# A change to a kernel

A Trainium2 kernel in Tile. Each change is traced through the code before it is run; then its result is given, and at the end why.

## The inputs

The reference program's inputs, by name, type and shape:

~~~text
x: float32 [16, 128, 96, 96]
L0_conv_ln1_w: float32 [128]
L0_conv_ln1_b: float32 [128]
L0_conv_wq: float32 [128, 128]
L0_conv_wk: float32 [128, 128]
L0_conv_wv: float32 [128, 128]
L0_conv_wp: float32 [128, 128]
L0_conv_ln2_w: float32 [128]
L0_conv_ln2_b: float32 [128]
L0_conv_w_in: float32 [512, 128, 1, 1]
L0_conv_w_dw: float32 [512, 1, 3, 3]
L0_conv_w_out: float32 [128, 512, 1, 1]
~~~

## The kernel

This version passes the check below. Parts that the changes do not touch are left out, as marked.

~~~python
import heapq
from contextlib import ExitStack
import concourse.bass as bass
import concourse.tile as tile
from concourse import mybir
from concourse.masks import make_block_diagonal, make_identity
from concourse._compat import with_exitstack
F32 = mybir.dt.float32
AF = mybir.ActivationFunctionType
ALU = mybir.AluOpType
AX = mybir.AxisListType
PSUM = bass.MemoryType.PSUM
HEADS = 8
EPS = 1e-5
UR = 4
BR = 12
PE_CHUNK = 3
# ... lines 18 to 24 stand in the diff
FIRST_TAP, THIRD_TAP = 7, 1
TOP_FIRST, TOP_THIRD = 7, 8
END_FIRST, END_THIRD = 1, 0
THIRDS = ((0, 1, (0,)), (1, 1, (0,)), (2, 1, (0,)), (3, 1, (0,)))
POOL_THIRDS = ()
FOURTHS = ()
# ... lines 31 to 33 left out
QT = 4
QB = 1
H_BANKS = 4
TR_BANKS = 0
BK_BANKS = 0
ACC_BANKS = 3
X1_BUFS = 2
XB_BUFS = 5
PR_BUFS = 7
H3_BUFS = 8
ZT_BUFS = 7
IN_TURN = ("zT", "tr", "h3", "pr", "xb", "x1")
AT = dict(
    load_w=8.85, weights=-1115.55, zeros=-3007.1, load_a=9.15, forth_a=-13.45, stats_a=342.05, variance_a=451.45,
# ... lines 48 to 50 left out
    hidden=418.25, kept=-261.05, products=719.4, add_last=374.1, tap=4.75, add_first=-2841.6, gelu=934.15,
    conv=420.9, conv_gelu=4.6, out=422.4, add=-1132.95, store=144.25, mix_0=441.5, residual_0=6.4, mixed_0=991.85,
    add_x_0=3457.3, gram_0=-32.2, forth_a_0=1643.1, forth_b_0=-7.6, stats_a_0=-369.9, stats_b_0=511.45,
    scaled_a_0=-2763, copied_a=-1171.4, copied_b=-1171.6, copied_a_0=4, copied_b_0=906.8, scaled_b_0=451.9,
    back_a_0=-31.55, back_b_0=260.7, place_a_0=995.05, place_b_0=577.35, shift_b_0=22.8, late=-369.55,
)
RANK = dict(tap=-1415.25, products=337.1, forth_a=-1411.95, forth_b=-1558.5, conv_gelu=-1485.55, mix=-1412.45)
STEP = dict(scaled=0.3, hidden=0.1, products=0.5, tap=0.166, conv=1.6, conv_tap=0.03, out=0.8, out_part=0.05)
# ... lines 59 to 73 stand in the diff
        place.turn = turn
        return place
class Plan:
    def __init__(self, **pools):
        self.free = {p: list(range(n)) for p, n in pools.items()}
        self.slot = {}
        self.ops, self.writer, self.readers, self.users = [], {}, {}, {}
        self.dma = 0.0
        self.two = self.held = self.lost = 0.0
    def op(self, engine, ns, place, work, reads, writes, result, own=None, dma=0, two=False):
        k = len(self.ops)
        needs = {}
        for t in reads:
            if t in self.writer:
                needs[self.writer[t]] = True
        for t in writes:
            if t in self.writer:
                needs[self.writer[t]] = True
            for r in self.readers.get(t, ()):
                needs[r] = True
        for t in reads:
            self.readers.setdefault(t, []).append(k)
        new = []
        for t in writes:
            self.writer[t], self.readers[t] = k, []
            if t[0] in self.free and t[:2] not in self.users and t[:2] not in new:
                new.append(t[:2])
        for t in {t[:2]: None for t in (*reads, *writes)}:
            if t[0] in self.free:
                self.users.setdefault(t, []).append(k)
                needs[self.users[t][0]] = True
        needs.pop(k, None)
        self.ops.append((engine, ns, place, work, list(needs), new, result, own or result, dma, two))
    def order(self):
# ... lines 108 to 142 left out
        def dispatch(engine, time):
# ... lines 144 to 161 left out
            ns, result, own = o[1], o[6], o[7]
# ... lines 163 to 165 left out
            elif engine == "POOL":
                rest = max(0, self.two - time)
                ns, result, own = rest + ns, rest + result, rest + own
                if o[9]:
                    self.held = time + ns
            if o[9] and engine == "DVE":
                rest = max(0, self.held - time)
                ns, result, own = rest + ns, rest + result, rest + own
# ... lines 174 to 187 left out
        while events:
            time, _, kind, what = heapq.heappop(events)
# ... lines 190 to 229 left out
):
    nc = tc.nc
    B, C, H, W = x.shape
    P = 128
    HID = w_in.shape[0]
    NCH = HID // P
    NB, NU, UPB = H // BR, H // UR, BR // UR
    UT = UR * W
    TPU = UT // P
    TPB = BR * W // P
    NTOK = H * W
    WP = W + 1
# ... lines 242 to 245 left out
    const = ctx.enter_context(tc.tile_pool(name="const", bufs=1))
    xpool = ctx.enter_context(tc.tile_pool(name="xpool", bufs=XB_BUFS))
    x1pool = ctx.enter_context(tc.tile_pool(name="x1pool", bufs=X1_BUFS))
# ... lines 249 to 256 left out
    acc = acc_banks[:, : BR * W].rearrange("p (r w) -> p r w", w=W)
    all_acc = [("acc", k) for k in range(ACC_BANKS)]
    ident = const.tile([P, P], F32, name="ident")
    make_identity(nc, ident)
    centre = const.tile([P, P], F32, name="centre")
    nc.vector.tensor_scalar(centre, ident, -1.0 / C, None, ALU.add)
    blocks = const.tile([P, P], F32, name="blocks")
    make_block_diagonal(nc, blocks, D)
    ones = const.tile([P, 1], F32, name="ones")
    nc.gpsimd.memset(ones, 1.0)
    mhalf = const.tile([P, QB * QT], F32, name="mhalf")
    nc.gpsimd.memset(mhalf, -0.5)
    def column(v, name):
        t = const.tile([P, 1], F32, name=name)
        nc.scalar.dma_start(out=t, in_=v.rearrange("(c o) -> c o", o=1))
        return t
    w1, b1 = column(ln1_w, "w1"), column(ln1_b, "b1")
    w2, b2 = column(ln2_w, "w2"), column(ln2_b, "b2")
    wv_sb = const.tile([P, P], F32, name="wv_sb")
    nc.scalar.dma_start(out=wv_sb, in_=wv)
    dw = const.tile([P, NCH, 9], F32, name="dw")
# ... lines 278 to 283 stand in the diff
    wvb = const.tile([P, 1], F32, name="wvb")
    ccol = const.tile([P, 2, 2], F32, name="ccol")
    ncq = const.tile([1, P], F32, name="ncq")
    wqkT = const.tile([P, 2 * P], F32, name="wqkT")
    cqk = const.tile([1, 2 * P], F32, name="cqk")
    wpT = const.tile([P, P], F32, name="wpT")
    winT = const.tile([P, NCH, P], F32, name="winT")
    woutT = const.tile([P, NCH, P], F32, name="woutT")
    comp = const.tile([P, 9, P], F32, name="comp")
    pad = ctx.enter_context(tc.tile_pool(name="pad", bufs=1))
    xn = pad.tile([P, (RING + 2) * WP + 2], F32, name="xn")
# ... lines 295 to 297 left out
    h1p = ctx.enter_context(tc.tile_pool(name="h1p", bufs=1))
    h1s = [h1p.tile([P, (BR + 2) * WP + 2], F32, name=f"h1_{n}") for n in range(NCH)]
    merged = h1p.tile([P, BR, W], F32, name="merged")
    pr_bufs = [h1p.tile([P, BR, W], F32, name=f"pr_{k}") for k in range(PR_BUFS)]
    h3_bufs = [h1p.tile([P, BR, W], F32, name=f"h3_{k}") for k in range(H3_BUFS)]
# ... lines 303 to 311 stand in the diff
        return (i * H + r) % RING
    def interior(i, u):
        return window(xn, ring_of(i, u * UR) + 1, UR, 1)
    def z_unit(i, u):
        return ("z", ring_of(i, u * UR) // UR)
    def flat(t):
        return t.rearrange("p r w -> p (r w)")
    def rows(t):
        return t.rearrange("p (r w) -> p r w", w=W)
    def x_unit(of, i, u):
        b, s = divmod(u, UPB)
        return of[i, b][:, s * UT : (s + 1) * UT]
    grams, mats, h3s, staged = {}, {}, {}, {}
    plan = Plan(
        tr=TR_BANKS, bk=BK_BANKS, h=H_BANKS, g=1, batch=4, zT=ZT_BUFS, x1=X1_BUFS, xb=XB_BUFS, pr=PR_BUFS, h3=H3_BUFS
    )
    op = plan.op
    def at(kind, place, i=1):
        return Place(place + AT[kind if i else kind + "_0"], RANK.get(kind, 0))
    def bank(key, n=4 * P):
        return banks[plan.slot["h", key]][:, :n]
    def z_units(r0, r1):
        return [("z", u) for u in range((r0 + UR - 1) // UR - 1, (r1 - 2) // UR + 1)]
    def t_mm(n):
        return 2 * max(111, 0.849 * n)
    def t_dve(n):
        return 100 + 1.067 * n if n > 2 * UT else 67 + 1.05 * n
    def t_act(n, scalars=0):
        return 105 + 93 * scalars + 0.832 * n
    def t_copy(n):
        return 50 + 0.832 * n if n > 256 else 84 + 0.832 * n
    def pe(ns, p, f, r, w):
        op("PE", ns, p, f, r, w, ns + 200 + SLACK, ns)
    def dve(ns, p, f, r, w, two=False, own=120):
        op("DVE", ns, p, f, r, w, ns + 120 + SLACK, ns + own, two=two)
# ... lines 347 to 365 stand in the diff
        def loads():
            a, b = (flat(h3_bufs[plan.slot["h3", ("weights", k)]]) for k in range(2))
            v["win"] = a[:, :HID].rearrange("p (n c) -> p n c", c=P)
            v["wout"], v["wp"] = a[:, HID : 2 * HID], a[:, 2 * HID : 2 * HID + P]
            v["wqk"], v["wqkT"] = b[:, : 2 * P], b[:, 2 * P : 4 * P]
            v["wt"] = b[:, 4 * P : 8 * P].rearrange("p (t c) -> p t c", c=P)
# ... lines 372 to 377 left out
        def transposed(kind, parts, kept, gives):
            key = ("weights", next(names))
            h = ("h", key)
            d = {}
            def forth():
                d["pt"] = bank(key)
                for k, part in enumerate(parts()):
                    nc.tensor.transpose(d["pt"][:, k * P : (k + 1) * P], part, ident)
            pe(440, at(kind, p), forth, mine, [h])
            dve(700, at(kind, p), lambda: kept(d["pt"]), [h], [("w", g) for g in gives] + mine[1:])
        def keep_qkp(pt):
            nc.vector.tensor_copy(v["wqkT"], pt[:, : 2 * P])
            nc.vector.tensor_scalar(wqkT, pt[:, : 2 * P], w1, None, ALU.mult)
            nc.vector.tensor_copy(wpT, pt[:, 2 * P : 3 * P])
            nc.vector.tensor_copy(v["wvT"], pt[:, 3 * P :])
            nc.vector.tensor_scalar(v["w1centre"], centre, w1, None, ALU.mult)
        def centred():
            pc = v["pc2"] = bank(("weights", "centred"))
            nc.tensor.matmul(pc[:, : 2 * P], lhsT=centre, rhs=wqkT, start=True, stop=True)
            nc.tensor.matmul(pc[:, 2 * P : 3 * P], lhsT=v["wvT"], rhs=v["w1centre"], start=True, stop=True)
            nc.tensor.matmul(pc[:, 3 * P : 3 * P + 1], lhsT=v["wvT"], rhs=b1, start=True, stop=True)
            for z in range(2):
                to = pc[:, 3 * P + 1 + z : 3 * P + 2 + z]
                nc.tensor.matmul(to, lhsT=v["wqkT"][:, z * P : (z + 1) * P], rhs=b1, start=True, stop=True)
        def keep_centred():
# ... lines 403 to 406 left out
            nc.vector.tensor_scalar(ccol[:, 0, :], c, 2.0, None, ALU.mult)
            nc.vector.scalar_tensor_tensor(ccol[:, 1, :], c, NTOK / 2.0, ccol[:, 0, :], ALU.mult, ALU.mult)
            nc.vector.tensor_scalar(ncq, cqk[:, :P], float(NTOK), None, ALU.mult)
        def biases():
            v["pc"] = bank(("weights", "biases"))[:1, : 2 * P]
            nc.tensor.matmul(v["pc"], lhsT=b1, rhs=v["wqkT"], start=True, stop=True)
        def comp_parts(ts):
            for t in ts:
# ... lines 415 to 426 stand in the diff
            nc.vector.tensor_tensor(unit, unit, wu, ALU.max)
            nc.vector.tensor_scalar(unit, unit, UNIT_MIN, 3 * UNIT_MIN, ALU.is_lt, ALU.mult)
            nc.vector.tensor_add(unit, unit, wu)
# ... lines 430 to 441 stand in the diff
        pe(440, at("weights", p), biases, [("w", "qk"), mine[1]], [("h", ("weights", "biases"))])
        dve(400, at("weights", p), lambda: nc.vector.tensor_copy(cqk, v["pc"]), [("h", ("weights", "biases"))], [("w", "qk")])
        pc = ("h", ("weights", "centred"))
        pe(1000, at("weights", p), centred, [("w", "qk"), mine[1]], [pc])
        dve(800, at("weights", p), keep_centred, [pc], [("w", "qk")])
        dve(700, at("late", p), unit_parts, [mine[0], ("w", "in")], [mine[1]])
# ... lines 448 to 455 stand in the diff
            lambda pt: nc.vector.tensor_copy(woutT.rearrange("p n c -> p (n c)"), pt), ["out"],
        )
        for t0 in (0, 4, 8):
            ts = range(t0, min(t0 + 4, 9))
            dve(170 * len(ts), at("late", p), lambda ts=ts: comp_parts(ts), [mine[0]], [mine[1]])
            transposed(
            "late",
                lambda ts=ts: [v["wt"][:, t % 4, :] for t in ts],
                lambda pt, ts=ts: nc.vector.tensor_scalar(
# ... lines 465 to 470 stand in the diff
    def x_band(i, b):
        return xv[i, :, b * BR * W : (b + 1) * BR * W]
    def load(p, i, b):
        key = x_key(i, b, False)
        def go():
            pool, of = (xpool, xbs) if key == "xb" else (x1pool, x1s)
            of[i, b] = pool.tile([P, BR * W], F32, tag="x", name=f"x_{i}_{b}")
            nc.sync.dma_start(out=of[i, b], in_=x_band(i, b))
        move(p, go, [], [(key, (i, b), s) for s in range(UPB)], T_MOVE, 0 if i or b else T_START)
    def norm(i, second, place_of):
        name = f"{'b' if second else 'a'}{i}"
        ab = "_b" if second else "_a"
        zTs = {}
        def xtok(u):
            return (x_key(i, u // UPB, second), (i, u // UPB), u % UPB)
        def x2(s, u):
# ... lines 487 to 489 left out
            def mix():
                pm = d["pm"] = bank((name, u), UT)
                nc.tensor.matmul(rows(pm), lhsT=mats[i][0], rhs=interior(i, u), start=True, stop=True)
                if (i, b) not in xbs:
                    xbs[i, b] = xpool.tile([P, BR * W], F32, tag="x", name=f"x2_{i}_{b}")
            def residual():
                xt = x_unit(xbs, i, u)
# ... lines 497 to 503 left out
            if loaded:
                pe(t_mm(UT), at("mix", s, i), mix, [*ins, xtok(u)], [pm])
                dve(t_dve(UT), at("residual", s, i), residual, [pm], [xtok(u)])
                return
            pe(t_mm(UT), at("mix", s, i), mix, ins, [pm, xtok(u)])
            act(t_act(UT, 1) - 43, at("mixed", s, i), mixed, [pm], [xtok(u)])
            if u % UPB == UPB - 1:
                xb = [xtok(b * UPB + k) for k in range(UPB)]
                add(at("add_x", s, i), add_x, [], xb)
        def pixels(s, m):
            d = {}
            qs = range(m * QB, (m + 1) * QB)
            early = i == 0 and (not second or m < EARLY)
            key_ = "h" if not TR_BANKS else "tr"
            def tr_of(q):
                return ("acc", q % ACC_BANKS) if early else (key_, (name, q, "tr"))
            by_dve = QT // 2 if early else 0
            apart = i == 0 and not second
            def forth(q):
                if early:
                    of = acc_banks[:, q % ACC_BANKS * 4 * P : (q % ACC_BANKS + 1) * 4 * P]
                else:
                    of = bank((name, q, "tr")) if key_ == "h" else trs_[plan.slot["tr", (name, q, "tr")]]
                d["pT", q] = of.rearrange("p (t c) -> p t c", c=P)
# ... lines 528 to 539 stand in the diff
                h, k = divmod(2 * j, QT)
                nc.vector.bn_stats(d["st"][:, j, :], zT(qs[h])[:, k : k + 2, :P].rearrange("p t c -> p c t"))
            def variance():
                d["mv"] = d["st"].rearrange("p j (t v) -> p (j t) v", v=3)
                ve = d["ve"] = small.tile([P, QB * QT], F32, tag="ve", name=f"ve_{name}_{m}")
                nc.gpsimd.tensor_scalar(ve, d["mv"][:, :, 2], 1.0 / C, EPS, ALU.mult, ALU.add)
            def power():
                rstd = d["rstd"] = small.tile([P, QB * QT], F32, tag="rstd", name=f"rstd_{name}_{m}")
                nc.gpsimd.tensor_tensor(rstd, d["ve"], mhalf, ALU.pow)
            def zT(q):
# ... lines 550 to 555 left out
                t = flat(h3_bufs[plan.slot["h3", ("zT", q // 2)]])
                for k in two:
                    zTs[k] = t[:, k % 2 * QT * (P + 1) : (k % 2 + 1) * QT * (P + 1)].rearrange("p (t c) -> p t c", c=P + 1)
                    nc.gpsimd.memset(zTs[k][:, :, P:], 1.0)
                return zTs[q]
            def copied(q):
                nc.scalar.copy(zT(q)[:, :, :P], d["pT", q])
            def scaled(engine, q, ks):
                z = zT(q)[:, ks[0] : ks[-1] + 1, :P]
                t = (q - qs[0]) * QT
                rstd = d["rstd"][:, t + ks[0] : t + ks[-1] + 1]
                engine.tensor_tensor(z, z, rstd.unsqueeze(2).to_broadcast([P, len(ks), P]), ALU.mult)
            def gram(q):
                if q == 0:
                    grams[i] = p_g.tile([P, 4 * P], F32, tag="g", name=f"g_{i}")
                for k in range(QT):
                    zt = zTs[q][:, k, :]
                    nc.tensor.matmul(
                        grams[i][:, : P + 1], lhsT=zt[:, :P], rhs=zt,
                        start=(q == 0 and k == 0), stop=(q == NU * TPU // QT - 1 and k == QT - 1),
                    )
            trs, bt = [tr_of(q) for q in qs], ("batch", (name, m))
            for q, tr in zip(qs, trs):
                units = {t // TPU: None for t in range(q * QT, (q + 1) * QT)}
                zt = zt_of(q)
                both = [(*zt, j) for j in range(2)]
# ... lines 582 to 588 stand in the diff
            pool(T_SMALL, at("variance" + ab, s), variance, [], [bt])
            pool(T_POWER, at("power" + ab, s), power, [], [bt])
            for h, q in enumerate(qs):
                zt, sh = zt_of(q), s + STEP["scaled"] * h
                if by_dve:
                    dve(by_dve * 150 + 60, at("scaled" + ab, sh, i), lambda q=q: scaled(nc.vector, q, range(by_dve)), [bt], [(*zt, 0)], True)
                pool((QT - by_dve) * T_SCALED + 100, at("scaled" + ab, sh, i), lambda q=q: scaled(nc.gpsimd, q, range(by_dve, QT)), [bt], [(*zt, 1)] if by_dve else [(*zt, 0), (*zt, 1)], True)
                if not second:
                    pe(QT * 228, at("gram", sh, i), lambda q=q: gram(q), [(*zt, 0), (*zt, 1), ("w", "ones")], [("g", i)])
        def zt_of(q):
            return ("h3", ("zT", q // 2), q % 2) if i == 0 and not second else ("zT", (name, q))
        def channels(s, u):
            d = {}
            def back():
                d["pB"] = bks[plan.slot["bk", (name, u)]][:, :UT] if BK_BANKS else bank((name, u, "back"), UT)
                for j in range(TPU):
# ... lines 605 to 617 stand in the diff
                copies.append((RING + 1, 0, RING // UR))
            if second and r == RING - UR and u < NU - 1:
                copies.append((0, UR - 1, -1))
# ... lines 621 to 629 stand in the diff
            for u in range(NU):
                x2(place_of(u * TPU), u)
        u = 0
        for m in range(NU * TPU // (QB * QT)):
            pixels(place_of(m * QB * QT), m)
            while u < NU and (u + 1) * TPU <= (m + 1) * QB * QT:
                channels(place_of(u * TPU), u)
                u += 1
    def attention(s, i):
        places_of = dict(kq="ma", em="ma", y="ma", gs="mb", e="mb", a="mb")
        columns = dict(ps_u=0, ps_r=256, ps_c=256, ps_n=384, ps_kq=0, ps_qk=128, ps_y=256, ps_m=0, ps_d=384)
        v = {}
        apart = i == 0
        mine = [("h", ("attention", i)) if apart else ("g", i), ("m", i)]
        def sb(shape, tag, pool=att):
            v[tag] = pool.tile(shape, F32, tag=places_of.get(tag, tag), name=f"{tag}_{i}")
            return v[tag]
        def ps(shape, tag):
            c = columns[tag]
            v[tag] = (bank(("attention", i)) if apart else grams[i])[: shape[0], c : c + shape[1]]
            return v[tag]
        def step(engine, ns, also=(), reads=(), writes=mine):
            def add(f):
                op(engine, ns, s, f, [("w", "qk"), *reads], [*writes, *also], ns + 200 + SLACK)
            return add
        wide = [("x1", ("attention", i), k) for k in range(2)]
        @step("ACT", 200, [("g", i)])
# ... lines 657 to 663 stand in the diff
            v["ps_k"] = ps([1, 2 * P], "ps_r")[:, P:]
            nc.tensor.matmul(v["ps_k"], lhsT=v["s"], rhs=wqkT[:, P:], start=True, stop=True)
        @step("DVE", 210, wide, mine, [])
        def _():
            t = v["wide"] = x1pool.tile([P, BR * W], F32, tag="x", name=f"wide_{i}")
            v["prod"], v["uk"], v["sk"], v["sqn"] = (
                t[:, : 2 * P], t[:, 2 * P : 3 * P], t[:1, 3 * P : 4 * P], t[:1, 4 * P : 5 * P]
            )
            nc.vector.tensor_add(v["sqn"], v["ps_r"][:, :P], ncq)
        @step("ACT", 300, wide[1:], mine, [])
        def _():
            nc.scalar.copy(v["uk"], v["ps_u"][:, P:])
            nc.scalar.copy(v["sk"], v["ps_k"])
# ... lines 677 to 683 stand in the diff
                zs = slice(z * P, (z + 1) * P)
                nc.tensor.matmul(pc[:, z : z + 1], lhsT=wqkT[:, zs], rhs=v["s"], start=True, stop=True)
                nc.tensor.matmul(pn[:, z : z + 1], lhsT=v["prod"][:, zs], rhs=ones, start=True, stop=True)
            kq = ps([P, P], "ps_kq")
# ... lines 688 to 694 stand in the diff
            nc.vector.tensor_add(n2, n2, ccol[:, 1, :])
            nc.vector.tensor_add(n2, v["ps_n"], n2)
            nc.vector.tensor_scalar(n2, n2, 1e-24, None, ALU.max)
        @step("POOL", 700)
        def _():
            nc.gpsimd.tensor_tensor(sb([P, 2], "rn"), v["n2"], mhalf[:, :2], ALU.pow)
        @step("DVE", 300)
        def _():
            nc.vector.tensor_scalar(sb([P, 1], "rq"), v["rn"][:, 0:1], float(D) ** -0.5, None, ALU.mult)
            nc.vector.tensor_scalar(sb([P, P], "kq"), v["ps_kq"], v["rn"][:, 1:2], None, ALU.mult)
        @step("PE", 110)
        def _():
            nc.tensor.transpose(ps([P, P], "ps_qk"), v["kq"], ident)
# ... lines 708 to 714 stand in the diff
            nc.vector.tensor_reduce(sb([P, 1], "den"), em, AX.X, ALU.add)
            nc.vector.reciprocal(sb([P, 1], "rden"), v["den"])
            nc.vector.tensor_scalar(sb([P, P], "a"), em, v["rden"], None, ALU.mult)
        @step("PE", 220)
        def _():
            nc.tensor.matmul(ps([P, P], "ps_y"), lhsT=v["a"], rhs=wpT, start=True, stop=True)
        @step("ACT", 160)
        def _():
            nc.scalar.copy(sb([P, P], "y"), v["ps_y"])
        @step("PE", 300)
        def _():
            nc.tensor.matmul(ps([P, P], "ps_m"), lhsT=wv_sb, rhs=v["y"], start=True, stop=True)
            nc.tensor.matmul(ps([P, 1], "ps_d"), lhsT=v["y"], rhs=wvb, start=True, stop=True)
        @step("ACT", 250)
        def _():
# ... lines 730 to 735 stand in the diff
        return h3s[g, n]
    def conv_job(j, g, n):
        i, b = divmod(g, NB)
        r0 = ring_of(i, b * BR)
        d = {}
        jn = (g, n)
        from_halo = b > 0 and (n != PE_CHUNK or not by_pe(g - 1))
        to_halo = b < NB - 1 and (n != PE_CHUNK or not by_pe(g + 1))
        h1_ = h1s[n]
        step = 4 if from_halo else 5
        row0 = 2 if from_halo else 0 if b else 1
        row1 = BR + 2 if b < NB - 1 else BR + 1
        chunks = [(k, min(k + step, row1)) for k in range(row0, row1, step)]
        def halo():
            nc.scalar.copy(window(h1_, 0, 2, 1), window(h1_, BR, 2, 1))
        def hidden(r, e):
            ph = d["ph", r] = bank((jn, r), (e - r) * W)
            nc.tensor.matmul(
                rows(ph), lhsT=winT[:, n, :], rhs=window(xn, r0 + r, e - r, 1), start=True, stop=True
            )
        def kept(r, e):
            nc.scalar.copy(window(h1_, r, e - r, 1), rows(d.pop(("ph", r))))
        def shifted(t):
            dy, dx = divmod(t, 3)
            return window(h1_, dy, BR, dx)
        def product(t):
            to = d["pr", t] = pr_bufs[plan.slot["pr", (jn, t)]]
            if t == by_pool:
                nc.gpsimd.tensor_scalar(to, shifted(t), ratio[:, n, t : t + 1], 1.0, ALU.mult, ALU.mult)
            else:
                nc.scalar.activation(to, shifted(t), AF.Copy, scale=ratio[:, n, t : t + 1])
        def merge():
            nc.gpsimd.tensor_tensor(merged, d["pr", dma_taps[0]], shifted(UNIT), ALU.add)
        def merge_too():
            nc.gpsimd.tensor_tensor(merged, merged, d["pr", dma_taps[3]], ALU.add)
        def tap(t):
            if t in (left[0], left[-1]):
                to = h3_of(g, n) if t == left[-1] else acc
# ... lines 774 to 794 stand in the diff
            (TOP_FIRST, TOP_THIRD, TOP_LAST) if b == 0
            else (END_FIRST, END_THIRD, END_LAST) if b == NB - 1 else (FIRST_TAP, THIRD_TAP, LAST_TAP)
        )
        dma_taps = () if last else (*DMA_TAPS, also) if third else DMA_TAPS
        if len(dma_taps) == 3 and 0 < b < NB - 1 and any(n == c and g % of in gs for c, of, gs in FOURTHS):
            dma_taps = (*dma_taps, FOURTH_TAP)
        by_pool = dma_taps[0] if third and any(n == c and g % of in gs for c, of, gs in POOL_THIRDS) else None
        left = [ahead, *(t for t in range(9) if t not in (ahead, UNIT, behind, *dma_taps)), behind]
        h1 = [("h1", n, k) for k in range(4)]
        h3 = [("h3", jn, s) for s in range(UPB)]
        for k, (r, e) in enumerate(chunks):
            ph = ("h", (jn, r))
            jk, zs = j + STEP["hidden"] * k, z_units(r0 + r, r0 + e)
            to = h1[k + 1 : k + 2] if r > 1 else h1[:2]
            pe(t_mm((e - r) * W), at("hidden", jk), lambda r=r, e=e: hidden(r, e), [*zs, ("w", "in")], [ph, *to])
            act(t_copy((e - r) * W), at("kept", jk), lambda r=r, e=e: kept(r, e), [ph], to)
        for k, t in enumerate(dma_taps):
            jk = j + STEP["products"] * (k if len(dma_taps) < 4 else (0, 2, 3, 1)[k])
            if t == by_pool:
                pool(T_POOL_PRODUCT, at("pool_product", j), lambda t=t: product(t), h1, [("pr", (jn, t))], True)
            else:
                act(t_act(BR * W, 1), at("products", jk), lambda t=t: product(t), h1, [("pr", (jn, t))])
# ... lines 817 to 821 left out
        for k, t in enumerate(left):
            r = [*h1, ("merged", 0)] if k == 0 and dma_taps else h1
            w = all_acc if k < len(left) - 1 else h3
            r = [*r, *all_acc] if k == len(left) - 1 else r
            dve(t_dve(tap_size(t)), at("tap", j + STEP["tap"] * k), lambda t=t: tap(t), r, w, k == 0, 190 if k == len(left) - 1 else 130)
        for t, p in zip(dma_taps[2:3], pr[2:3]):
            add(at("add_last", j), lambda t=t: add_products(t), [p], [pr[1]])
        if len(dma_taps) > 1:
            add(at("add_first", j), add_h3, [pr[1]], h3)
        if to_halo:
# ... lines 832 to 843 stand in the diff
                d["pc"] = rows(bank((g, PE_CHUNK, s), UT))
            lo, hi, cut = inside(t, b * BR + s * UR, UR)
# ... lines 846 to 864 stand in the diff
        po = ("h", ("out", g, s))
        order = sorted(range(NCH), key=lambda n: (n != PE_CHUNK, n))
        def product(k, n):
            if k == 0:
                d["po"] = bank(("out", g, s), UT)
            nc.tensor.matmul(
                rows(d["po"]), lhsT=woutT[:, n, :], rhs=h3s[g, n][:, s * UR : (s + 1) * UR, :],
                start=(k == 0), stop=(k == NCH - 1),
            )
        def add_here():
            xt = x_unit(xbs, i, s + b * UPB)
            nc.vector.tensor_add(xt, d["po"], xt)
        def store(k, n):
            at_ = slice(b * BR * W + k * UT, b * BR * W + (k + n) * UT)
            nc.sync.dma_start(out=ov[i, :, at_], in_=xbs[i, b][:, k * UT : (k + n) * UT])
        for k, n in enumerate(order):
            pk = p + STEP["out_part"] * k
            pe(t_mm(UT), at("out", pk), lambda k=k, n=n: product(k, n), [*(("h3", (g, m), s) for m in (order if k == 0 else [n])), ("w", "out")], [po])
        band_ = [("xb", (i, b), k) for k in range(UPB)]
        dve(t_dve(UT), at("add", p), add_here, [po], [("xb", (i, b), s)])
        if g == NG - 1:
            move(at("store", p), lambda: store(s, 1), [("xb", (i, b), s)], [], T_MOVE / UPB)
        elif s == UPB - 1:
            move(at("store", p), lambda: store(0, UPB), band_, [], T_MOVE)
    def by_pe(g):
        k = NG - 1 - g
        return k in PE_LAST if k < NB else k % PE_OF in PE_BANDS
    NG = B * NB
    jobs, first = [], []
    for g in range(NG):
        first.append(len(jobs))
        jobs += [(g, n) for n in range(NCH) if n != PE_CHUNK or not by_pe(g)]
    first += [len(jobs), len(jobs) + NCH]
    band = len(jobs) / NG
    def job_of(g):
        return g * band
    weights(-17.0)
    zeros(-17.0)
    for i in range(B):
        start2 = job_of(NB * i - 1)
        end1 = start2 - NORM1_END
        start1 = job_of(NB * (i - 1)) if i else end1 - 8
        norm(i, False, lambda t: start1 + (end1 - start1) * t / (NU * TPU))
        attention(at("attention", start2), i)
        norm(i, True, lambda t: start2 + band * t / TPB)
        for j, (g, n) in enumerate(jobs):
            if g // NB == i:
                conv_job(j, g, n)
        for g in range(NB * i, NB * (i + 1)):
            for s in range(UPB):
                if by_pe(g):
                    by_matmuls(first[g] + STEP["conv"] * s, g, s)
                ffn_out(first[g + 1] + STEP["out"] * s, g, s)
    with tc.manual_schedule():
        for work in plan.order():
# ... lines 920 to 939 left out
~~~

## The check

Each version is built for the chip and then run in the instruction-level simulator with its race detector on. The run must end, and the outputs must be finite and agree with the reference within bounds. A version can fail by a data race, a semaphore race, a deadlock, NaN or inf, wrong values, a read of memory that it has not written, or a refusal by the build. The simulator fills memory that was never written with NaN and refuses most reads of bytes that still belong to an earlier tile. Tile gives a tile its slot at its first write; tiles of one tag take their slots in the order in which the code first writes them, while other ready work may be reordered; a deadlock over slots is found when the kernel is built.

## Change 1, to the kernel above

~~~diff
--- before.py
+++ after.py
@@ -18,7 +18,6 @@
 PE_BANDS = (0, 3, 6, 10, 13, 16, 20, 23, 26)
 PE_OF = 30
 PE_LAST = (0, 1, 3, 4, 6)
-TINY = 1e-20
 UNIT_MIN = 1e-18
 UNIT = 4
 DMA_TAPS = (3, 5)
@@ -59,15 +58,14 @@
 SLACK = 300
 NORM1_END = 6.0
 EARLY = 5
-WAIT = dict(POOL=350, SP=1300, ACT=1300)
+WAIT = dict(POOL=1090, SP=1300, ACT=1300)
 T_START = 2300
-T_VARIANCE = 420
-T_POWER = 350 + 165 * QT * QB
-T_SMALL = 220
+T_POWER = 360 + 165 * QT * QB
+T_SMALL = 190
 T_MERGE = 2400
 T_POOL_PRODUCT = 1190
 T_SCALED = 225
-T_ADD, T_MOVE = 3060, 1640
+T_ADD, T_MOVE, T_LAND = 2950, 1400, 500
 class Place(float):
     def __new__(cls, turn, rank):
         place = float.__new__(cls, turn + rank)
@@ -278,6 +276,10 @@
     ratio = const.tile([P, NCH, 9], F32, name="ratio")
     unit = const.tile([P, NCH], F32, name="unit")
     per_unit = const.tile([P, NCH], F32, name="per_unit")
+    kn = const.tile([P, NCH], F32, name="kn")
+    ksum = const.tile([P, 3, NCH], F32, name="ksum")
+    edge = const.tile([P, 6], F32, name="edge")
+    edgeT = const.tile([6, P], F32, name="edgeT")
     nc.scalar.dma_start(out=dw, in_=w_dw.rearrange("(n p) o kh kw -> p n (o kh kw)", p=P))
     none = const.tile([P, 1], F32, name="none")
     nc.scalar.copy(none, ones)
@@ -303,9 +305,9 @@
     zT_bufs = [h1p.tile([P, QT, P + 1], F32, name=f"zT_{k}") for k in range(ZT_BUFS)]
     def window(t, r, n, dx=0):
         return t[:, r * WP + dx : (r + n) * WP + dx].rearrange("p (r w) -> p r w", w=WP)[:, :, :W]
-    def inside(t, r0, n):
+    def inside(t, r0, n, padded=False):
         dy, dx = divmod(t, 3)
-        cut = slice(max(0, 1 - dx), W - max(0, dx - 1))
+        cut = slice(0, W) if padded else slice(max(0, 1 - dx), W - max(0, dx - 1))
         lo, hi = max(0, 1 - dy - r0), min(n, H + 1 - dy - r0)
         return lo, hi, cut
     def ring_of(i, r):
@@ -347,19 +349,18 @@
     def pool(ns, p, f, r, w, port=False):
         op("POOL", ns, p, f, r, w, ns + 80 + SLACK, ns + 80, two=port)
     def add(p, f, r, w):
-        op("POOL", 930, p, f, r, w, 1400 + SLACK, dma=T_ADD)
+        op("POOL", 890, p, f, r, w, T_LAND + SLACK, dma=T_ADD)
     def move(p, f, r, w, ns, first=0):
         op("SP", 60 + first, p, f, r, w, 900 + SLACK, dma=ns)
     def act(ns, p, f, r, w):
         op("ACT", ns, p, f, r, w, ns + 150 + SLACK, ns + 150)
+    def pads(t):
+        return t[:, 0 : (BR + 2) * WP + 1 : WP]
     def zeros(p):
-        def around(t, r):
-            nc.gpsimd.memset(t[:, : r * WP].rearrange("p (r w) -> p r w", w=WP)[:, :, :1], 0.0)
-            nc.gpsimd.memset(t[:, r * WP :], 0.0)
         for t in zT_bufs:
             op("POOL", 300, at("zeros", p - 1), lambda t=t: nc.gpsimd.memset(t[:, :, P:], 1.0), [], [("w", "ones")], 500)
         for t in h1s:
-            op("POOL", 1000, at("zeros", p), lambda t=t: around(t, BR + 2), [], [("w", "in")], 1200)
+            op("POOL", 100, at("zeros", p), lambda t=t: nc.gpsimd.memset(pads(t), 0.0), [], [("w", "in")], 300)
     def weights(p):
         mine = [("h3", ("weights", k)) for k in range(2)]
         v, names = staged, iter(range(99))
@@ -415,12 +416,6 @@
                 nc.vector.tensor_scalar(
                     v["wt"][:, t % 4, :], v["win"][:, PE_CHUNK, :], dw[:, PE_CHUNK, t : t + 1], None, ALU.mult
                 )
-        def shifts():
-            nc.vector.tensor_tensor(none, w2, w2, ALU.mult)
-            nc.vector.tensor_scalar(none, none, TINY * TINY, TINY, ALU.is_lt, ALU.mult)
-            nc.vector.tensor_add(w2, w2, none)
-            nc.vector.reciprocal(none, w2)
-            nc.vector.tensor_mul(b2, b2, none)
         def units():
             wu = dw[:, :, UNIT]
             nc.vector.tensor_scalar(unit, wu, -1.0, None, ALU.mult)
@@ -430,12 +425,40 @@
             nc.vector.reciprocal(per_unit, unit)
             for n in range(NCH):
                 nc.vector.tensor_scalar(ratio[:, n, :], dw[:, n, :], per_unit[:, n : n + 1], None, ALU.mult)
+        def centred_in():
+            pc = v["pc3"] = bank(("weights", "centred in"))
+            nc.tensor.matmul(pc, lhsT=centre, rhs=winT.rearrange("p n c -> p (n c)"), start=True, stop=True)
+            pk = v["pk"] = bank(("weights", "shift"))
+            for n in range(NCH):
+                nc.tensor.matmul(pk[:, n : n + 1], lhsT=v["wt"][:, n, :], rhs=b2, start=True, stop=True)
+        def keep_in(pt):
+            nc.vector.tensor_copy(v["wt"].rearrange("p n c -> p (n c)"), pt)
+            nc.vector.tensor_scalar(winT.rearrange("p n c -> p (n c)"), pt, w2, None, ALU.mult)
+        def keep_centred_in():
+            nc.vector.tensor_copy(winT.rearrange("p n c -> p (n c)"), v["pc3"])
+            nc.vector.tensor_copy(kn, v["pk"][:, :NCH])
+            for n in range(NCH):
+                nc.vector.tensor_scalar(pads(h1s[n]), pads(h1s[n]), kn[:, n : n + 1], -1.0, ALU.add, ALU.mult)
+            for z, (lo, hi) in enumerate(((0, 9), (3, 9), (0, 6))):
+                nc.vector.tensor_reduce(ksum[:, z, :], ratio[:, :, lo:hi], AX.X, ALU.add)
+                nc.vector.tensor_mul(ksum[:, z, :], ksum[:, z, :], kn)
+                for side in range(2):
+                    to = edge[:, 2 * z + side : 2 * z + side + 1]
+                    nc.vector.tensor_reduce(to, ratio[:, PE_CHUNK, lo + 2 * side : hi : 3], AX.X, ALU.add)
+            nc.vector.tensor_scalar(edge, edge, kn[:, PE_CHUNK : PE_CHUNK + 1], -1.0, ALU.mult, ALU.mult)
+        def edges():
+            v["pe"] = bank(("weights", "edge"))[:6, :P]
+            nc.tensor.transpose(v["pe"], edge, ident)
+        def centred_conv(ts):
+            pc = v["pc4"] = bank(("weights", "centred conv", ts[0]))[:, : len(ts) * P]
+            nc.tensor.matmul(
+                pc, lhsT=centre, rhs=comp[:, ts[0] : ts[-1] + 1, :].rearrange("p t c -> p (t c)"), start=True, stop=True
+            )
         def unit_parts():
             for n in range(NCH):
                 nc.vector.tensor_scalar(v["wt"][:, n, :], v["win"][:, n, :], unit[:, n : n + 1], None, ALU.mult)
         op("SP", 60, at("load_w", p), loads, [], mine, 2500, dma=2 * T_MOVE)
         dve(1400, at("weights", p), units, mine[:1], [("w", "in")])
-        dve(400, at("weights", p), shifts, mine[:1], [("w", "in"), ("w", "conv"), ("w", "shift")])
         transposed(
             "weights", lambda: [v["wqk"][:, :P], v["wqk"][:, P:], v["wp"], wv_sb], keep_qkp, ["qk"]
         )
@@ -448,8 +471,14 @@
         transposed(
             "late",
             lambda: [v["wt"][:, n, :] for n in range(NCH)],
-            lambda pt: nc.vector.tensor_scalar(winT.rearrange("p n c -> p (n c)"), pt, w2, None, ALU.mult), ["in"],
+            keep_in, ["in"],
         )
+        pc, pk = [("h", ("weights", "centred in"))], [("h", ("weights", "shift"))]
+        pe(1200, at("late", p), centred_in, [("w", "in"), mine[1]], pc + pk)
+        dve(3300, at("late", p), keep_centred_in, pc + pk, [("w", "in")])
+        pk = [("h", ("weights", "edge"))]
+        pe(230, at("late", p), edges, [("w", "in")], pk)
+        dve(200, at("late", p), lambda: nc.vector.tensor_copy(edgeT, v["pe"]), pk, [("w", "conv")])
         transposed(
             "late",
             lambda: [v["wout"][:, n * P : (n + 1) * P] for n in range(NCH)],
@@ -465,6 +494,14 @@
                     comp[:, ts[0] : ts[-1] + 1, :].rearrange("p t c -> p (t c)"), pt[:, : len(ts) * P],
                     w2, None, ALU.mult,
                 ), ["conv"],
+            )
+            pc = ("h", ("weights", "centred conv", ts[0]))
+            pe(220 * len(ts), at("late", p), lambda ts=ts: centred_conv(ts), [("w", "conv")], [pc])
+            dve(
+                170 * len(ts), at("late", p),
+                lambda ts=ts: nc.vector.tensor_copy(
+                    comp[:, ts[0] : ts[-1] + 1, :].rearrange("p t c -> p (t c)"), v["pc4"]
+                ), [pc], [("w", "conv")],
             )
     def x_key(i, b, second):
         return "xb" if second or i == 0 and b < XB_BUFS else "x1"
@@ -528,12 +565,7 @@
                 for k in range(QT):
                     b, j = divmod(q * QT + k, TPB)
                     xt = (xbs if x_key(i, b, second) == "xb" else x1s)[i, b]
-                    if second:
-                        nc.tensor.matmul(
-                            d["pT", q][:, k, :], lhsT=xt[:, j * P : (j + 1) * P], rhs=centre, start=True, stop=True
-                        )
-                    else:
-                        nc.tensor.transpose(d["pT", q][:, k, :], xt[:, j * P : (j + 1) * P], ident)
+                    nc.tensor.transpose(d["pT", q][:, k, :], xt[:, j * P : (j + 1) * P], ident)
             def stats(j):
                 if j == 0:
                     d["st"] = small.tile([P, QB * QT // 2, 6], F32, tag="st", name=f"st_{name}_{m}")
@@ -582,7 +614,7 @@
                 if apart and q % 2 == 0:
                     four = [(*zt_of(k), j) for k in (q, q + 1) for j in range(2)]
                     op("POOL", 200, at("zeros", s), lambda q=q: zT(q), [], four, 300)
-                pe((228 if second else 112) * QT, at("forth" + ab, s, i), lambda q=q: forth(q), [xtok(u) for u in units], [tr, both[0]])
+                pe(112 * QT, at("forth" + ab, s, i), lambda q=q: forth(q), [xtok(u) for u in units], [tr, both[0]])
                 act(t_copy(QT * P), at("copied" + ab, s, i), lambda q=q: copied(q), [tr], both)
             for j in range(QB * QT // 2):
                 dve(341, at("stats" + ab, s, i), lambda j=j: stats(j), [(*zt_of(qs[2 * j // QT]), 0)], [bt])
@@ -605,13 +637,10 @@
                     q, k = divmod(u * TPU + j, QT)
                     nc.tensor.transpose(d["pB"][:, j * P : (j + 1) * P], zTs[q][:, k, :P], ident)
             def place():
-                if second:
-                    nc.scalar.activation(interior(i, u), rows(d["pB"]), AF.Identity, bias=b2)
-                else:
-                    nc.scalar.copy(interior(i, u), rows(d["pB"]))
+                nc.scalar.copy(interior(i, u), rows(d["pB"]))
             def place_row(r, row):
                 to = window(xn, r, 1, 1)
-                nc.scalar.activation(to, rows(d["pB"])[:, row : row + 1, :], AF.Identity, bias=b2)
+                nc.scalar.copy(to, rows(d["pB"])[:, row : row + 1, :])
             copies = []
             r = ring_of(i, u * UR)
             if second and r == 0 and u > 0:
@@ -621,9 +650,9 @@
             pb = ("bk", (name, u)) if BK_BANKS else ("h", (name, u, "back"))
             quads = {(u * TPU + j) // QT: None for j in range(TPU)}
             pe(112 * TPU, at("back" + ab, s, i), back, [(*zt_of(q), k) for q in quads for k in range(2)], [pb, z_unit(i, u)])
-            act(t_act(UT, 1) - 43 if second else t_copy(UT), at("place" + ab, s, i), place, [pb, ("w", "shift")] if second else [pb], [z_unit(i, u)])
+            act(t_copy(UT), at("place" + ab, s, i), place, [pb], [z_unit(i, u)])
             for r, row, of in copies:
-                act(225, at("place" + ab, s, i), lambda r=r, row=row: place_row(r, row), [pb, ("w", "shift")], [("z", of)])
+                act(t_copy(W), at("place" + ab, s, i), lambda r=r, row=row: place_row(r, row), [pb], [("z", of)])
         for u in range(0, NU if not second else 0, UPB):
             load(at("load_a", place_of(u * TPU)), i, u // UPB)
         if second:
@@ -657,7 +686,7 @@
         def _():
             nc.scalar.copy(sb([P, P + 1], "gs"), grams[i][:, : P + 1])
             v["gsb"], v["s"] = v["gs"][:, :P], v["gs"][:, P:]
-        @step("PE", 760)
+        @step("PE", 1060)
         def _():
             nc.tensor.matmul(ps([P, 2 * P], "ps_u"), lhsT=v["gsb"], rhs=wqkT, start=True, stop=True)
             nc.tensor.matmul(ps([1, P], "ps_r"), lhsT=v["s"], rhs=wqkT[:, :P], start=True, stop=True)
@@ -677,7 +706,7 @@
         @step("DVE", 350, wide[:1], mine, [])
         def _():
             nc.vector.tensor_mul(v["prod"], v["ps_u"], wqkT)
-        @step("PE", 1100, wide)
+        @step("PE", 1850, wide)
         def _():
             pn, pc = ps([P, 2], "ps_n"), ps([P, 2], "ps_c")
             for z in range(2):
@@ -688,7 +717,7 @@
             nc.tensor.matmul(kq, lhsT=v["uk"], rhs=wqkT[:, :P], start=True, stop=False)
             nc.tensor.matmul(kq, lhsT=v["sk"], rhs=cqk[:, :P], start=False, stop=False)
             nc.tensor.matmul(kq, lhsT=cqk[:, P:], rhs=v["sqn"], start=False, stop=True)
-        @step("DVE", 320)
+        @step("DVE", 670)
         def _():
             n2 = sb([P, 2], "n2")
             nc.vector.tensor_mul(n2, v["ps_c"], ccol[:, 0, :])
@@ -708,7 +737,7 @@
         @step("ACT", 2900)
         def _():
             nc.scalar.activation(sb([P, P], "e"), v["ps_qk"], AF.Exp, scale=v["rq"])
-        @step("DVE", 700)
+        @step("DVE", 1060)
         def _():
             em = sb([P, P], "em")
             nc.vector.tensor_mul(em, v["e"], blocks)
@@ -730,6 +759,13 @@
             nc.scalar.copy(sb([P, P], "mwT", keep), v["ps_m"])
             nc.scalar.copy(sb([P, 1], "d", keep), v["ps_d"])
             mats[i] = v["mwT"], v["d"]
+    def row_parts(b, r0, r1):
+        parts = []
+        if b == 0 and r0 == 0:
+            parts, r0 = [(0, 1, 1)], 1
+        if b == NB - 1 and r1 == BR:
+            parts, r1 = [*parts, (BR - 1, BR, 2)], BR - 1
+        return [*parts, (r0, r1, 0)]
     def h3_of(g, n):
         if (g, n) not in h3s:
             h3s[g, n] = h3_bufs[plan.slot["h3", (g, n)]]
@@ -774,21 +810,22 @@
                 also = acc if t == left[-1] else merged if dma_taps else shifted(UNIT)
                 nc.vector.scalar_tensor_tensor(to, shifted(t), ratio[:, n, t : t + 1], also, ALU.mult, ALU.add)
                 return
-            lo, hi, cut = inside(t, b * BR, BR)
+            lo, hi, cut = inside(t, b * BR, BR, True)
             to = acc[:, lo:hi, cut]
             nc.vector.scalar_tensor_tensor(
                 to, shifted(t)[:, lo:hi, cut], ratio[:, n, t : t + 1], to, ALU.mult, ALU.add
             )
         def tap_size(t):
-            lo, hi, cut = inside(t, b * BR, BR)
+            lo, hi, cut = inside(t, b * BR, BR, True)
             return BR * W if t in (left[0], left[-1]) else (hi - lo) * (cut.stop - cut.start)
         def add_products(t):
             nc.gpsimd.dma_start(out=d["pr", dma_taps[1]], in_=d["pr", t], accum_op=ALU.add)
         def add_h3():
             nc.gpsimd.dma_start(out=h3_of(g, n), in_=d["pr", dma_taps[1]], accum_op=ALU.add)
         def gelu(s0, s1):
-            h3 = h3_of(g, n)[:, s0 * UR : s1 * UR, :]
-            nc.scalar.activation(h3, h3, AF.Gelu)
+            for r0, r1, z in row_parts(b, s0 * UR, s1 * UR):
+                h3 = h3_of(g, n)[:, r0:r1, :]
+                nc.scalar.activation(h3, h3, AF.Gelu, bias=ksum[:, z, n : n + 1])
         last = j == len(jobs) - 1
         third = any(n == c and g % of in gs for c, of, gs in THIRDS)
         ahead, also, behind = (
@@ -832,12 +869,14 @@
             act(t_copy(2 * W), at("halo", j), halo, h1[3:], h1[:1])
         for s in range(0, UPB, 1 if last else UPB):
             e = s + 1 if last else UPB
-            act(t_act((e - s) * UT), at("gelu", j), lambda s=s, e=e: gelu(s, e), [], h3[s:e])
+            ns = sum(t_act((y - x) * W, 1) for x, y, _ in row_parts(b, s * UR, e * UR))
+            act(ns, at("gelu", j), lambda s=s, e=e: gelu(s, e), [], h3[s:e])
     def by_matmuls(p, g, s):
         i, b = divmod(g, NB)
         r0 = ring_of(i, b * BR + s * UR)
         d = {}
         pc = ("h", (g, PE_CHUNK, s))
+        parts = row_parts(b, s * UR, (s + 1) * UR)
         order = [UNIT, *(t for t in range(9) if t != UNIT)]
         def product(t):
             if t == order[0]:
@@ -846,19 +885,32 @@
             dy, dx = divmod(t, 3)
             nc.tensor.matmul(
                 d["pc"][:, lo:hi, cut], lhsT=comp[:, t, :], rhs=window(xn, r0 + dy, UR, dx)[:, lo:hi, cut],
-                start=(t == order[0]), stop=(t == order[-1]),
+                start=(t == order[0]), stop=False,
             )
+            if t == order[-1]:
+                for k0, k1, z in parts:
+                    nc.tensor.matmul(
+                        d["pc"][:, k0 - s * UR : k1 - s * UR, 0 : W : W - 1], lhsT=edgeT,
+                        rhs=ident[:6, 2 * z : 2 * z + 2].unsqueeze(1).to_broadcast([6, k1 - k0, 2]),
+                        start=False, stop=(k0, k1, z) == parts[-1],
+                    )
         def columns(t):
             lo, hi, cut = inside(t, b * BR + s * UR, UR)
             return (hi - lo) * (cut.stop - cut.start)
         def gelu():
-            nc.scalar.activation(h3_of(g, PE_CHUNK)[:, s * UR : (s + 1) * UR, :], d["pc"], AF.Gelu)
+            for k0, k1, z in parts:
+                nc.scalar.activation(
+                    h3_of(g, PE_CHUNK)[:, k0:k1, :], d["pc"][:, k0 - s * UR : k1 - s * UR, :], AF.Gelu,
+                    bias=ksum[:, z, PE_CHUNK : PE_CHUNK + 1],
+                )
         for k, t in enumerate(order):
             dy = t // 3
             lo, hi, _ = inside(t, b * BR + s * UR, UR)
             zs = z_units(r0 + dy + lo, r0 + dy + hi)
-            pe(t_mm(columns(t)), at("conv", p + STEP["conv_tap"] * k), lambda t=t: product(t), [*zs, ("w", "conv")], [pc])
-        act(t_act(UT), at("conv_gelu", p), gelu, [pc], [("h3", (g, PE_CHUNK), s)])
+            ns = t_mm(columns(t)) + (222 * len(parts) if t == order[-1] else 0)
+            pe(ns, at("conv", p + STEP["conv_tap"] * k), lambda t=t: product(t), [*zs, ("w", "conv")], [pc])
+        ns = sum(t_act((k1 - k0) * W, 1) for k0, k1, _ in parts)
+        act(ns, at("conv_gelu", p), gelu, [pc], [("h3", (g, PE_CHUNK), s)])
     def ffn_out(p, g, s):
         i, b = divmod(g, NB)
         d = {}
~~~

### Trace

1. The hunks in order.
   - Constants: `TINY` and `T_VARIANCE` go; plan timings change; `T_LAND` is new.
   - New const tiles `kn` [128,NCH], `ksum` [128,3,NCH], `edge` [128,6], `edgeT` [6,128].
   - `inside` gains `padded`.
   - `zeros` clears only `pads(t)` of each h1 buffer.
   - `shifts` goes. Added: `centred_in`, `keep_in`, `keep_centred_in`, `edges`, `centred_conv`, with "h" keys "centred in", "shift", "edge", "centred conv".
   - `forth` of the second norm becomes a plain transpose; `place` and `place_row` become copies, without token ("w","shift").
   - Attention step times change.
   - `row_parts` is new; taps use padded columns; both gelus get a bias; `by_matmuls` gets an edge matmul.

2. Algebra. Is the centring lost? Before, the second norm transposed against `centre`; now z is rstd times the raw pixel. `keep_in` writes winT = w2·pt, then `centred_in` forms centre·winT (centre is symmetric), which `keep_centred_in` copies back. A hidden row is then Win·diag(w2)·centre·z, as needed. The statistics come from `bn_stats` variances, which do not change with the mean. For comp, `centred_conv` does the same per group. Centring has moved into both consumers of xn in the FFN. The mixing matmul reads z of the first norm, which was never centred, so nothing is lost there.

3. Bias. `kn` is wt·b2, with `v["wt"]` as lhsT. Which data does wt hold then? `unit_parts` writes win·unit into it, [hidden,c]; the transposes give pt as [c,hidden]; `keep_in` copies unscaled pt back into wt. So lhsT is [c,hidden] with unit but without w2, and rhs is b2 [128,1]: kn = unit·Win·b2. `transposed` lists `mine[1:]` among the writes of that DVE op, and `centred_in` reads `mine[1]`; the later `comp_parts` writes `mine[1]` and so waits for that reader. The removed `shifts` had divided b2 by w2 in place; b2 is now raw and its former reader `bias=b2` is gone. Consistent.

4. Padding. A true padded zero must be -kn in shifted values. `pads` takes 0, WP, ..., (BR+2)·WP: 15 elements with BR=12. `memset` gives 0, then `tensor_scalar(pads, pads, kn, -1.0, add, mult)` gives -(0+kn). Does a tap reach another, unwritten element? With dx=0 a row starts at r·WP, a pad. With dx=2 row 13 ends at 13·WP+2+W-1 = 14·WP, the fifteenth pad. Element 14·WP+1, formerly cleared, is cut by `[:, :, :W]`. `kept` and `halo` write from dx=1, W wide, so columns 1 to W, and never a pad. The pads survive all bands.

5. Rows. At b=0 row 0 of h1 is not computed (row0=1). `inside(...,True)` still gives lo=1 for dy=0, and the first tap 7 and the third 8 have dy=2. DMA taps 3 and 5 have dy=1. At the last band dy=2 gets hi=11, while END taps 1 and 0 have dy=0. The LAST values stand in omitted lines and are untouched. Skipped rows give no kn, so the bias there must omit those taps: ksum z=1 sums taps 3..8, z=2 sums 0..5, z=0 all nine. `row_parts(0,0,12)` is [(0,1,1),(1,12,0)]; a middle band [(0,12,0)]; the last [(0,11,0),(11,12,2)]. Each row is covered once.

6. Matmul path. Here columns are cut, so column 0 lacks dx=0 taps and column W-1 lacks dx=2. `edge` holds -kn·sum over `lo+2*side : hi : 3`: z=0 takes {0,3,6} and {2,5,8}; z=1 {3,6} and {5,8}; z=2 {0,3} and {2,5}. These are the missing taps. The transpose gives edgeT [6,128]; rhs `ident[:6, 2z:2z+2]` broadcast to [6,rows,2] picks rows 2z and 2z+1; the output slice `0:W:W-1` is {0,W-1}. K=6 on both operands; output [128,rows,2].

7. Accumulation. Does the edge matmul overwrite? The Trainium skill's PSUM page says a write without `first_mm` adds where the written bit is set. UNIT goes first with start over all rows and columns, setting every column's bit; later taps and edge parts have start=False. All list [pc] as a write, so the plan keeps them in order; stop falls on the last part. The strided output is fp32 in one bank, and that page describes such outputs as only slower and setting only addressed columns. The gelu reads pc after the last.

8. Scale check: ratio·kn = (dw/unit)·unit·Win·b2 = dw·Win·b2 for both paths, comp being win·dw. The clamp on unit affects only magnitudes near 1e-18.

9. Operands of the added ops. DVE reads PSUM singly (`pc3`, `pk`, `v["pe"]`, `pc4`) and writes SBUF. `centred_in` writes 512 fp32, one bank; `pk` uses four columns of a second, each matmul a complete group, so start clearing bits harms no data. The reduce from [128,4,hi-lo] gives [128,4]; from a stride-3 slice gives [128,1]. ACT takes `ksum[:, z, n:n+1]` as a [128,1] bias. GpSimd touches no PSUM.

10. Order by tokens. ksum and the pads are written under ("w","in"); `hidden` reads that, then kept, taps and gelu follow. edgeT is under ("w","conv"), read by every conv product. The conv gelu also reads ksum: the `edges` op needs ("w","in"), so edgeT and ("w","conv") come after ksum. In the "centred conv" loop the next group's `transposed` write of ("w","conv") waits for the copy of `pc4`, so `v["pc4"]` is not replaced early. Each group keeps its own key; the lambdas bind `ts`.

11. Could the two fresh "h" slots of `centred_in` stall the plan? Four slots exist, and each weights key is short-lived through a PE and a DVE op. The allocator's lines are left out; `loads` already takes two slots of one pool in one op. Is ("w","shift") still read? Both printed readers drop it. Whether omitted lines name `T_VARIANCE` cannot be seen; the printed variance op uses `T_SMALL`.

12. Space: the new tiles add 16+48+24+512 bytes per partition before rounding, which is small; the total cannot be formed.

13. Weighing: no fault follows from the printed lines. The riskiest new access is the tap read of pad columns, closed by the 15-element `pads` under ("w","in") and by `kept` starting at column 1; next is the edge matmul, closed by UNIT's full-region start. The forecast is that the version passes, with residual risk in the hidden allocator and the strided or broadcast matmul operands.

Verdict before the run: it passes the check (chance of passing: 83 in 100).

### Result

The version read memory that it had not written, or went out of bounds.

~~~text
RuntimeError: Attempt to read data for sbuf tensor h1_0_141 (id: 35) accessed memory that's uninitialized
~~~

## Trying a fix

The message says that an instruction read bytes of `h1_0` that nothing had written. `weights(-17.0)` is called before `zeros(-17.0)`, and `Plan.op` makes an op wait only for writers and readers recorded before it. `keep_centred_in`, which writes ("w","in"), is recorded first; each memset of `pads(t)`, also under ("w","in"), therefore waits for it. The change's new line `nc.vector.tensor_scalar(pads(h1s[n]), pads(h1s[n]), ...)` reads these pads, starting with n=0, before any memset. Even without the refusal, the later memset would replace -kn by zero. A repair that keeps these memsets has to record them first. Swapping the two calls supplies both orders through the existing token; an added read token in `weights` would not help, since its writer would still be recorded later.

~~~diff
--- before.py
+++ after.py
@@ -951,6 +951,6 @@
     def job_of(g):
         return g * band
+    zeros(-17.0)
     weights(-17.0)
-    zeros(-17.0)
     for i in range(B):
         start2 = job_of(NB * i - 1)
~~~

With `zeros` recorded first, `units` and every later writer of ("w","in") wait for the pad memsets, so `keep_centred_in` reads zeros and leaves -kn for the taps. No tile, slot or byte is added, and the memsets wait for nothing in `weights`, so no cycle arises. The remaining risk is a fault hidden behind this early stop, in the edge matmul, the biases or the slot order; it weighs less than the clear cause. Chance of passing: 87 in 100.

The patched version passed the check.

The run confirms the call order as the fault: with only the two calls swapped the version passes, though the patched version was not run on a chip. The patch cures the fault and keeps the whole change. In the plan it makes `units` wait for memsets of buffers that it does not touch. A token of the pads' own, written by `zeros` and named by `keep_centred_in`, would spare that, but needs the swap as well.

## Why change 1 failed

The rule is the kernel's own: `Plan.op` takes an op's needs from `self.writer` and `self.readers` as they stand at the call, so a shared token that at least one of two ops writes orders them as they were recorded, and the early place of `zeros` cannot override `needs`. The lines of `order` that enforce `needs` are left out; the message and the run that passed after the swap agree with this reading.

Before the change the same call order was safe, because no printed op in `weights` touched h1.

By the code a chip would be harmed too where kn is not zero: the late memset leaves 0 in pads where the algebra needs -kn (not run).

The trace in hindsight. Step 4 went wrong: "`memset` gives 0, then `tensor_scalar(pads, pads, kn, -1.0, add, mult)` gives -(0+kn)". It assumed that the memset came first, and never asked which of the two writers is recorded first. Step 10 then checked only the readers of `("w", "in")` and not the order of its writers (`edges`, which it names, is itself recorded before the memsets), and step 13 closed the pad access on that token. Step 13's "no fault follows from the printed lines" is therefore false.

The printed code showed it: the end of the kernel has `weights(-17.0)` followed by `zeros(-17.0)`, and the change puts a new read of h1 inside `weights`. The trace treated a shared token as proof of the wanted order, when it enforced the opposite one. Steps 6 and 7, on the edge matmul and its accumulation, hold. Step 5 lists the last band's parts in the wrong order (`row_parts` puts `(BR - 1, BR, 2)` first), which is harmless.

To carry over. When a change adds a read of a buffer, alone or in a read-modify-write, to a setup routine, check that the routine that initialises it is recorded earlier. In a planner that derives dependencies from call order, a shared token that at least one of the ops writes fixes the order of the calls, whichever order was intended.
